# A change to a kernel

A Trainium2 kernel in raw Bass. Each change is traced through the code before it is run; then its result is given, and at the end why.

## The inputs

From the reference program:

~~~python
kernel_name = 'mk_seq_preln_d1_jaxref_r8_afb540'
_drawn_inputs = setup_inputs
def setup_inputs(seed: int=0):
    np.random.seed(seed)
    _w = jnp.asarray
    def _L0_attn_setup():
        import jax, jax.numpy as jnp
        import numpy as np
        DIM = 128
        HEADS = 16
        HEAD_DIM = 64
        key = jax.random.key(seed)
        ks = jax.random.split(key, 6)
        inner = HEADS * HEAD_DIM
        s = 0.02
        return {'x': jax.random.normal(ks[0], (2, 256, DIM), dtype=jnp.float32), 'Wq': jax.random.normal(ks[1], (DIM, inner), dtype=jnp.float32) * s, 'Wk': jax.random.normal(ks[2], (DIM, inner), dtype=jnp.float32) * s, 'Wv': jax.random.normal(ks[3], (DIM, inner), dtype=jnp.float32) * s, 'Wo': jax.random.normal(ks[4], (inner, DIM), dtype=jnp.float32) * s, 'bo': jax.random.normal(ks[5], (DIM,), dtype=jnp.float32) * s}
    _L0_attn_in = _L0_attn_setup()
    def _L0_ffn_setup():
        import jax, jax.numpy as jnp
        import numpy as np
        B, S, D_IN, D_OUT = (16, 512, 128, 128)
        ACT_BITS = 8
        QB = float(2 ** (ACT_BITS - 1) - 1)
        key = jax.random.key(seed)
        k1, k2, k3 = jax.random.split(key, 3)
        x = jax.random.normal(k1, (B, S, D_IN), dtype=jnp.float32)
        ternary_weight = jax.random.randint(k2, (D_OUT, D_IN), 0, 3, dtype=jnp.int32)
        bias = jax.random.normal(k3, (D_OUT,), dtype=jnp.float32)
        act_scale = (jnp.max(jnp.abs(x)) / QB).astype(jnp.float32)
        return {'x': x, 'ternary_weight': ternary_weight, 'bias': bias, 'act_scale': act_scale}
    _L0_ffn_in = _L0_ffn_setup()
    _d = {'L0_attn_x': _L0_attn_in['x'], 'L0_attn_Wq': _L0_attn_in['Wq'], 'L0_attn_Wk': _L0_attn_in['Wk'], 'L0_attn_Wv': _L0_attn_in['Wv'], 'L0_attn_Wo': _L0_attn_in['Wo'], 'L0_attn_bo': _L0_attn_in['bo'], 'L0_ffn_ternary_weight': _L0_ffn_in['ternary_weight'], 'L0_ffn_bias': _L0_ffn_in['bias'], 'L0_ffn_act_scale': _L0_ffn_in['act_scale']}
    _x0 = _d['L0_attn_x']
    _d['L0_attn_x'] = jax.random.normal(jax.random.fold_in(jax.random.key(seed), 1), (1, 2048, 128), dtype=_x0.dtype)
    del _x0
    return _d
def setup_inputs(seed=0):
    import zlib
    import numpy as np
    out = dict(_drawn_inputs(seed))
    spreads = {}
    factors = {'L0_attn_Wq': 8.0,
     'L0_attn_Wk': 8.0,
     'L0_attn_Wv': 4.546,
     'L0_attn_Wo': 4.562,
     'L0_attn_bo': 3.103}
    for name, (base, spread) in spreads.items():
        noise = np.random.default_rng([zlib.crc32(name.encode()), seed]).standard_normal(out[name].shape)
        drawn = base * np.exp(spread * noise) if base else spread * noise
        out[name] = jnp.asarray(drawn.astype(out[name].dtype))
    for name, factor in factors.items():
        out[name] = (out[name] * factor).astype(out[name].dtype)
    return out
~~~

## The kernel

This version passes the check below. Parts that the changes do not touch are left out, as marked.

~~~python
from contextlib import ExitStack
import numpy as np
import concourse.bass as bass
from concourse import mybir
F32 = mybir.dt.float32
F32R = mybir.dt.float32r
I32 = mybir.dt.int32
ALU = mybir.AluOpType
ACT = mybir.ActivationFunctionType
AX = mybir.AxisListType
P = 128
SEQ, DIM = 2048, 128
HEADS, HEAD = 16, 64
PAIRS = HEADS // 2
BLOCK = 512
BLOCKS = SEQ // BLOCK
TILES = SEQ // P
PER_BLOCK = BLOCK // P
UNITS = sum(PER_BLOCK * (b + 1) for b in range(BLOCKS))
ITEMS = 2 * UNITS
AHEAD = 44
RING = 5
FIRST = 8
SPLIT = 31
SHARED = {2, 3}
SMALLEST_N = 256
MASKED = -1e30
LOWEST = -3e38
SCALE = 1.0 / 8.0
EPS = 1e-5
QB = 127.0
ROUND = 1.5 * 2.0 ** 23
HI, LO = 0, 1
A, B = 0, 1
UNIT = [(b, j) for b in range(BLOCKS) for j in range(PER_BLOCK * (b + 1))]
ITEM = [(b, h, r, ch) for b in range(BLOCKS) for h in (A, B) for r in range(PER_BLOCK) for ch in range(b + 1)]
UNIT0 = [UNIT.index((b, 0)) for b in range(BLOCKS)]
ITEM_END = [max(k for k, it in enumerate(ITEM) if it[0] == b) + 1 for b in range(BLOCKS)]
FIRST_EVENTS = {
# ... lines 40 to 44 left out
}
EVENTS = {
    1: ("v", 0, 6), 2: ("sum", -1, 3), 4: ("out", -1, 3), 5: ("k", 1, 0), 6: ("sum", 0, 0), 8: ("shift", 0, 2),
    9: ("k", 1, 1), 10: ("v", 0, 7), 11: ("q", 1, 0), 12: ("out", 0, 0), 13: ("q", 1, 1), 14: ("sum", 0, 1),
    16: ("v", 1, 0), 17: ("k", 1, 2), 18: ("out", 0, 1), 19: ("shift", 0, 3), 20: ("v", 1, 1), 21: ("q", 1, 2),
    22: ("v", 1, 2), 24: ("v", 1, 3), 25: ("k", 1, 3), 26: ("sum", 0, 2), 28: ("v", 1, 4),
    29: ("q", 1, 3), 30: ("out", 0, 2), 31: ("shift", 1, 0), 32: ("shift", 1, 1), 33: ("v", 1, 5),
}
LAST_EVENTS = {
    27: ("qturn", 0, 0), 28: ("prod", 0, 0), 34: ("qturn", 0, 1), 36: ("prod", 0, 1), 46: ("qturn", 0, 2),
    48: ("prod", 0, 2), 49: ("qturn", 0, 3), 50: ("prod", 0, 3),
}
LAST_ROOTS = {18: (0,), 26: (1,), 34: (2,), 45: (3,)}
LAST_WORK = {
    16: ("measure", 0), 19: ("invert", 0), 21: ("measure", 1), 22: ("round", 0), 24: ("clip", 0), 27: ("invert", 1),
    29: ("round", 1), 31: ("clip", 1), 32: ("measure", 2), 35: ("invert", 2), 37: ("round", 2), 39: ("clip", 2),
    45: ("measure", 3), 46: ("invert", 3), 47: ("round", 3), 48: ("clip", 3),
}
LAST_HELP = {
    20: ("normalise", 0), 23: ("probe", 0), 28: ("normalise", 1), 30: ("probe", 1), 36: ("normalise", 2),
    38: ("probe", 2), 46: ("normalise", 3), 47: ("probe", 3),
}
PER_PAIR = {"k": BLOCKS, "q": BLOCKS, "v": TILES // 4, "shift": BLOCKS, "sum": BLOCKS, "out": BLOCKS,
            "qturn": 0, "prod": 0}
EVENT_KINDS = tuple(PER_PAIR)
BEFORE = [
    ("ln", 0), ("split", 0), ("stats", 1), ("turn", 0), ("stats", 2), ("k", 0), ("roots", 1), ("q", 0), ("v", 0),
    ("end", "k", 0), ("norm", 1), ("end", "q", 0), ("turn", 1), ("v", 1), ("k", 1), ("tw", 0), ("items", 0, 4),
    ("warm", 0), ("q", 1), ("items", 4, 8), ("end", "k", 1), ("turn", 2), ("shift", 0), ("end", "q", 1),
    ("turn", 3), ("k", 2), ("items", 8, 10), ("q", 2), ("items", 10, 12), ("end", "k", 2), ("unit", 0),
    ("items", 12, 14), ("v", 2), ("end", "q", 2), ("items", 14, 16), ("unit", 1), ("items", 16, 18), ("values", 0),
    ("items", 18, 20), ("v", 3), ("items", 20, 22), ("unit", 2), ("items", 22, 24), ("values", 1),
    ("items", 24, 26), ("shift", 1), ("unit", 3), ("items", 26, 28), ("k", 3), ("items", 28, 30), ("values", 2),
# ... lines 78 to 83 left out
EARLY_ITEMS = list(range(8))
FIRST_BANK = {("k", 0): "max_0", ("q", 0): "max_1", ("k", 1): "st_1b", ("q", 1): "o", ("q", 2): "o"}
BESIDE = [e for e in BEFORE if FIRST_BANK.get(e) == "o"]
POOL_HELPS = [e for e in BEFORE if e in [(kind, c) for kind in "kq" for c in range(2, BLOCKS)]]
class Pair:
    def __init__(self, index):
        self.index = index
    def __add__(self, n):
        return Pair(self.index + n)
    @property
    def parity(self):
        return self.index % 2
    @property
    def exists(self):
        return 0 <= self.index < PAIRS
    @property
    def is_first(self):
        return self.index == 0
    @property
    def is_last(self):
        return self.index == PAIRS - 1
    def count(self, per_pair, c):
        value = per_pair * self.index + c
        return value if value > 0 else None
def wait(eng, sem, value):
    if value is not None:
        eng.wait_ge(sem, value)
def at_step(pair, s):
    return (pair + 1, s - UNITS) if s >= UNITS else (pair, s)
def events_at(pair, s):
    now, u = at_step(pair, s)
    table = FIRST_EVENTS if now.is_first else EVENTS
    if u in table:
        kind, rel, arg = table[u]
        if (now + rel).exists and not (kind == "v" and (now + rel).parity):
            return [(kind, now + rel, arg)]
    if pair.is_last and s in LAST_EVENTS:
        kind, rel, arg = LAST_EVENTS[s]
        return [(kind, pair, arg)]
    return []
def items_at(pair, s):
    now, u = at_step(pair, s)
    found = []
    for k in (2 * u + AHEAD, 2 * u + AHEAD + 1):
        of, k = (now + 1, k - ITEMS) if k >= ITEMS else (now, k)
        if of.exists:
            found.append((of, k))
    return found
def first_column(b, j):
    return P * max(0, j - PER_BLOCK * b)
def build(nc, x, wq, wk, wv, wo, bo, tw, fbias, ascale, out):
    with ExitStack() as ctx:
        def sb(name, shape, dt=F32):
            return ctx.enter_context(nc.sbuf_tensor(name, shape, dt))
        def ps(name, shape):
            return ctx.enter_context(nc.psum_tensor(name, shape, F32))
        def sem(name):
            return ctx.enter_context(nc.semaphore(name))
        x_sb = sb("x_sb", [P, TILES, DIM])
# ... lines 143 to 146 left out
        wo_sb = [sb(f"wo_{i}", [P, DIM]) for i in range(2)]
# ... lines 148 to 152 left out
        probs = [sb(f"probs_{i}", [P, 2, BLOCK]) for i in range(RING)]
        acc = [sb(f"acc_{i}", [P, 2, BLOCK]) for i in range(2)]
# ... lines 155 to 158 left out
        o_raw = sb("o_raw", [P, BLOCK])
        o_norm = sb("o_norm", [P, BLOCK])
        rec = sb("rec", [P, BLOCK // 32])
        recip = sb("recip", [P, BLOCK])
        yT = sb("yT", [P, SEQ])
        ident = sb("ident", [P, P])
        mask_qk = sb("mask_qk", [P, P])
        ones = sb("ones", [P, HEAD])
# ... lines 167 to 178 left out
        st_ps = [ps(f"st_{i}", [P, 2, BLOCK]) for i in range(2)]
        max_ps = [ps(f"max_{i}", [P, BLOCK]) for i in range(2)]
        o_ps = ps("o_ps", [P, BLOCK])
        misc = ps("misc", [P, BLOCK])
# ... lines 183 to 206 left out
        filled = {k: sem(f"filled_{k}") for k in PER_PAIR}
        drained = {k: sem(f"drained_{k}") for k in PER_PAIR}
# ... lines 209 to 215 left out
        probs_done = sem("probs_done")
        diagonal_done = sem("diagonal_done")
        values_done = sem("values_done")
        acc_shared = sem("acc_shared")
        acc_pool = sem("acc_pool")
        o_copied = sem("o_copied")
# ... lines 222 to 230 left out
        ACC_POOL = [PER_BLOCK * (b + 1) - 1 for b in range(BLOCKS)]
        ACC_POOL0 = [sum(ACC_POOL[:b]) for b in range(BLOCKS)]
        ACC_POOL_PAIR = sum(ACC_POOL)
        QY_DMAS = 16 * 4
        def is_shared(pair, b):
            return b in SHARED or (pair.is_last and b == BLOCKS - 1)
        def shared_count(pair, b, n):
            blocks = [c for c in sorted(SHARED) if c < b]
            return pair.count(sum(ACC_POOL[c] for c in SHARED), sum(ACC_POOL[c] for c in blocks) + n)
        def acc_ready(eng, pair, b):
            if is_shared(pair, b):
                wait(eng, acc_shared, shared_count(pair, b, ACC_POOL[b]))
            wait(eng, acc_pool, pair.count(ACC_POOL_PAIR, ACC_POOL0[b] + ACC_POOL[b]))
        def wait_probs(eng, pair, u):
            b, j = UNIT[u]
            if j < PER_BLOCK * b:
                wait(eng, probs_done, pair.count(UNITS, u + 1))
            else:
                wait(eng, diagonal_done, pair.count(TILES, j + 1))
        def probs_summed(eng, pair, u):
            b, j = UNIT[u]
            if is_shared(pair, b):
                wait(eng, acc_shared, shared_count(pair, b, max(j, 1)))
            wait(eng, acc_pool, pair.count(ACC_POOL_PAIR, ACC_POOL0[b] + max(j, 1)))
        def normalise(eng, ts):
            for t in ts:
                ins = eng.tensor_scalar(xn[:, t, :], x_sb[:, t, :], mean_var[:, t, 0:1], inv[:, t:t + 1],
                                        ALU.subtract, ALU.mult)
            return ins
        def split_weights(eng, pair):
            wait(eng, wraw_in, pair.count(40, 40 if pair.parity else 48))
            wait(eng, filled["q"], pair.count(BLOCKS, 0))
            if not pair.parity:
                wait(eng, filled["v"], pair.count(TILES // 4, 0))
            n = slice(0, 2) if pair.parity else slice(0, 4)
            eng.tensor_copy(w_split[:, HI, n, :], w_raw[:, n, :]).then_inc(w_hi, 1)
            wait(eng, w_hi, pair.count(1, 1))
            eng.tensor_tensor(w_split[:, LO, n, :], w_raw[:, n, :], w_split[:, HI, n, :].bitcast(F32),
                              ALU.subtract).then_inc(w_done, 1)
        def lows(kind, pair, arg):
            at = slice(BLOCK * arg, BLOCK * (arg + 1))
            his = (kx if kind == "k" else qx)[pair.parity]
            to = ky[pair.parity] if kind == "k" else his
            a, b = (slice(0, HEAD), slice(HEAD, P)) if kind == "k" else (slice(HEAD, P), slice(0, HEAD))
            return ((to[A][a, at], his[A][0:HEAD, at].bitcast(F32), slice(0, HEAD)),
                    (to[B][b, at], his[B][HEAD:P, at].bitcast(F32), slice(HEAD, P)))
        def unit_before(pair, u, n):
            return (pair, u - n) if u >= n else (pair + -1, u - n + UNITS)
        def prev_event(pair, s):
            for t in range(s - 1, s - 1 - UNITS, -1):
                got = events_at(pair, t) if t >= 0 else events_at(pair + -1, t + UNITS)
                if got and got[0][0] not in ("qturn", "prod"):
                    return got[0]
        def before_prev(n):
            for e in reversed(BEFORE[:n]):
                if e[0] in EVENT_KINDS and FIRST_BANK.get(e) == FIRST_BANK.get(BEFORE[n]):
                    return e[0], Pair(0), e[1]
        def bank(kind, pair, arg):
            named = {"max_0": max_ps[0], "max_1": max_ps[1], "st_1b": st_ps[1][:, 1, :], "o": o_ps}
            return named[FIRST_BANK[kind, arg]] if pair.is_first and (kind, arg) in FIRST_BANK else misc
        def last_bank(kind, arg):
            if kind == "out":
                return o_ps if arg == BLOCKS - 1 else misc
            return max_ps[("qturn", "prod").index(kind)]
        def spare(e):
            n = POOL_HELPS.index(e)
            return yT[:, BLOCK * n:BLOCK * (n + 1)]
        def helped_tiles(b):
            return range(PER_BLOCK * b + (2 if b == BLOCKS - 1 else 0), PER_BLOCK * (b + 1))
        def item_bank(pair, k):
            if pair.is_first and k in EARLY_ITEMS:
                return (max_ps[0], max_ps[1], st_ps[0][:, 0, :], st_ps[0][:, 1, :])[k % 4], 4
            return max_ps[k % 2], 2
        def event_gone(pe, kind, pair, arg):
            if kind == "sum":
                wait(pe, o_scaled, pair.count(BLOCKS, arg + 1))
            elif pair.is_first and (kind, arg) in POOL_HELPS:
                pe.wait_ge(spare_full, POOL_HELPS.index((kind, arg)) + 1)
            else:
                wait(pe, drained[kind], pair.count(PER_PAIR[kind], arg + 1))
        block = ctx.enter_context(nc.Block())
        def all_steps(step):
            for n in range(PAIRS):
                for s in range(FIRST, FIRST + UNITS if n < PAIRS - 1 else max(LAST_EVENTS) + 2):
                    step(Pair(n), s)
        @block.sync
        def _(sp):
            def load_qkv(pair):
                for n, w in enumerate((wq, wk)):
                    sp.dma_start(w_raw[:, n, :], w.rearrange("k (n c) -> k n c", c=P)[:, pair.index, :]
                                 ).then_inc(wraw_in, 16)
                if not pair.parity:
                    sp.dma_start(w_raw[:, 2:4, :].rearrange("k n c -> k (n c)"),
                                 wv.rearrange("k (n c) -> k n c", c=2 * P)[:, pair.index // 2, :]).then_inc(wraw_in, 16)
            def move_v(pair):
                wait(sp, values_done, pair.count(UNITS, UNIT0[BLOCKS - 1] + 1))
                sp.dma_start(v_sb[1][:, :, :], xn[:, :, :]).then_inc(v_moved, 16)
            def load_wo(pair):
                sp.dma_start(wo_sb[pair.parity][:, :], wo.rearrange("(n p) d -> p n d", p=P)[:, pair.index, :]
                             ).then_inc(wo_in[pair.parity], 16)
            def double_k(pair, c):
                wait(sp, hi_done["k"], pair.count(2 * BLOCKS, 2 * c + 2))
                at = slice(BLOCK * c, BLOCK * (c + 1))
                ka, kb = kx[pair.parity]
                sp.dma_start(ka[HEAD:P, at].bitcast(F32), ka[0:HEAD, at].bitcast(F32)).then_inc(k_twice[c], 16)
                sp.dma_start(kb[0:HEAD, at].bitcast(F32), kb[HEAD:P, at].bitcast(F32)).then_inc(k_twice[c], 16)
# ... lines 337 to 392 left out
        def _(pe):
            def project(kind, pair, c):
                n = "qk".index(kind)
                at = slice(BLOCK * c, BLOCK * (c + 1))
                if c == 0:
                    wait(pe, w_done, pair.count(1, 1))
                to = bank(kind, pair, c)
                pe.matmul(to[:, :], w_split[:, HI, n, :], xT[HI][:, at], start=True, stop=False)
                pe.matmul(to[:, :], w_split[:, HI, n, :], xT[LO][:, at], start=False, stop=False)
                pe.matmul(to[:, :], w_split[:, LO, n, :], xT[HI][:, at], start=False, stop=True
                          ).then_inc(filled[kind], 1)
            def project_v(pair, n):
                if n == 0:
                    wait(pe, w_done, pair.count(1, 1))
                for half in range(2):
                    at = slice(P * (2 * n + half), P * (2 * n + half + 1))
                    to = misc[:, 2 * P * half:2 * P * (half + 1)]
                    w_hi2, w_lo2 = (w_split[:, part, 2:4, :].rearrange("p n c -> p (n c)") for part in (HI, LO))
                    pe.matmul(to, xT[HI][:, at], w_hi2, start=True, stop=False, skip_group_check=True)
                    pe.matmul(to, xT[HI][:, at], w_lo2, start=False, stop=False, skip_group_check=True)
                    mm = pe.matmul(to, xT[LO][:, at], w_hi2, start=False, stop=True, skip_group_check=True)
                mm.then_inc(filled["v"], 1)
            def event(kind, pair, arg, before):
                if kind in ("qturn", "prod"):
                    pe.wait_ge(max_taken, PAIRS * ITEMS)
                    wait(pe, drained[kind], arg or None)
                    if kind == "prod":
                        pe.wait_ge(drained["qturn"], arg + 1)
                elif before and not (kind == "out" and pair.is_last and arg == BLOCKS - 1):
                    event_gone(pe, *before)
                if kind in ("k", "q"):
                    project(kind, pair, arg)
                elif kind == "v":
                    project_v(pair, arg)
                elif kind == "shift":
                    wait(pe, row_max_done, pair.count(BLOCKS, arg + 1))
                    pe.transpose(misc[0:2 * PER_BLOCK, 0:P], row_max[arg % 2][:, :], ident[:, :]
                                 ).then_inc(filled["shift"], 1)
                elif kind == "sum":
                    acc_ready(pe, pair, arg)
                    pe.matmul(misc[0:HEAD, :], ones[:, :], acc[arg % 2][:, A, :], start=True, stop=True)
                    pe.matmul(misc[HEAD:P, :], ones[:, :], acc[arg % 2][:, B, :], start=True, stop=True
                              ).then_inc(filled["sum"], 1)
                elif kind == "out" and pair.is_last:
                    pe.wait_ge(drained["out"], BLOCKS * (PAIRS - 2) + arg + 1)
                    to = last_bank(kind, arg)
                    if arg == BLOCKS - 1:
                        pe.wait_ge(o_copied, BLOCKS * PAIRS)
                    for r in range(PER_BLOCK):
                        at = slice(P * r, P * (r + 1))
                        pe.matmul(to[:, at], yT[:, BLOCK * arg:BLOCK * (arg + 1)][:, at], ident[:, :],
                                  start=(r == 0), stop=False, skip_group_check=True)
                    pe.wait_ge(o_scaled, BLOCKS * (PAIRS - 1) + arg + 1)
                    if arg == 0:
                        wait(pe, wo_in[pair.parity], wo_loads(pair))
                    for r in range(PER_BLOCK):
                        at = slice(P * r, P * (r + 1))
                        mm = pe.matmul(to[:, at], o_norm[:, at], wo_sb[pair.parity][:, :], start=False, stop=True,
                                       skip_group_check=True)
                    mm.then_inc(filled["out"], 1)
                elif kind == "out":
                    wait(pe, o_scaled, pair.count(BLOCKS, arg + 1))
                    if arg == 0:
                        wait(pe, wo_in[pair.parity], wo_loads(pair))
                    pe.matmul(misc[:, :], wo_sb[pair.parity][:, :], o_norm[:, :], start=True, stop=True
                              ).then_inc(filled["out"], 1)
                elif kind == "qturn":
                    pe.wait_ge(quant_done, arg + 1)
                    for r in range(PER_BLOCK):
                        mm = pe.transpose(last_bank(kind, arg)[:, P * r:P * (r + 1)], quant[arg % 2][:, P * r:P * (r + 1)], ident[:, :])
                    mm.then_inc(filled[kind], 1)
                elif kind == "prod":
                    pe.wait_ge(twt_done, 1)
                    for r in range(PER_BLOCK):
                        mm = pe.matmul(last_bank(kind, arg)[:, P * r:P * (r + 1)], quantT[:, P * r:P * (r + 1)], twT[:, :],
                                       start=True, stop=True, skip_group_check=True)
                    mm.then_inc(filled[kind], 1)
            def wo_loads(pair):
                return 16 * (pair.index // 2 + 1)
            def item(pair, k):
                b, h, r, ch = ITEM[k]
                if h == A and r == 0 and ch == 0:
                    wait(pe, drained["q"], pair.count(BLOCKS, b + 1))
                    wait(pe, k_twice[b], pair.count(32, 32))
                to, ago = item_bank(pair, k)
# ... lines 478 to 482 left out
            def scores(pair, u):
                b, j = UNIT[u]
                if j == 0:
                    wait(pe, drained["k"], pair.count(BLOCKS, b + 1))
                    wait(pe, qy_in[b % 2], pair.count(2 * QY_DMAS, (b // 2 + 1) * QY_DMAS))
                of, v = unit_before(pair, u, 2)
# ... lines 489 to 491 left out
                for h in (A, B):
# ... lines 493 to 496 left out
                    mm = pe.matmul(to[:, c0:BLOCK], ky[pair.parity][h][:, keys], qy[b % 2][h][:, c0:BLOCK],
                                   start=False, stop=True, skip_group_check=True)
                mm.then_inc(scores_done, 1)
            def values(pair, u):
                b, j = UNIT[u]
                if j == 0:
                    if not pair.parity:
                        wait(pe, drained["v"], pair.count(TILES // 4, PER_BLOCK // 2 * (b + 1)))
                    elif b == 0:
                        wait(pe, v_moved, pair.count(8, 8))
                    wait(pe, o_copied, pair.count(BLOCKS, b))
                wait_probs(pe, pair, u)
                c0 = first_column(b, j)
                last = j == PER_BLOCK * (b + 1) - 1
                for h in (A, B):
                    mm = pe.matmul(o_ps[HEAD * h:HEAD * (h + 1), c0:BLOCK],
                                   v_sb[pair.parity][:, j, HEAD * h:HEAD * (h + 1)],
                                   probs[u % RING][:, h, c0:BLOCK], start=(j == 0), stop=last,
                                   skip_group_check=True)
                mm.then_inc(values_done, 1)
            pe.wait_ge(consts, 1)
            for n, e in enumerate(BEFORE):
                if e[0] == "turn":
                    c = e[1]
                    pe.wait_ge(xn_done, c + 1)
                    if c == 2:
                        pe.wait_ge(twt_done, 1)
                    elif c == 3:
                        pe.wait_ge(drained["k"], 2)
                    for r in range(PER_BLOCK):
                        mm = pe.transpose(st_ps[c // 2][:, c % 2, P * r:P * (r + 1)], xn[:, PER_BLOCK * c + r, :],
                                          ident[:, :])
                    mm.then_inc(xt_turned, 1)
                elif e[0] == "items":
                    pe.wait_ge(xlo_done, 2)
                    pe.wait_ge(drained["k"], 1)
                    for k in range(e[1], e[2]):
                        item(Pair(0), k)
# ... lines 535 to 551 left out
                elif e[0] == "tw":
                    pe.wait_ge(tw_done, 1)
                    pe.transpose(st_ps[1][:, 0, 0:P], tw_f[:, :], ident[:, :]).then_inc(twt_turned, 1)
            pe.wait_ge(consts, 4)
            def step(pair, s):
# ... lines 557 to 561 left out
                if now.exists:
                    scores(now, u)
                if not u % 2:
                    for of, k in found:
                        item(of, k)
                    for ago in (2, 1):
                        of, v = unit_before(now, u, ago)
                        if of.exists and (now.exists or u == 0):
                            values(of, v)
                for kind, of, arg in events_at(pair, s):
                    event(kind, of, arg, prev_event(pair, s))
            all_steps(step)
        @block.scalar
        def _(act):
            def event(kind, pair, arg):
                at = slice(BLOCK * arg, BLOCK * (arg + 1))
                if kind in ("k", "q"):
                    wait(act, filled[kind], pair.count(BLOCKS, arg + 1))
                    to = (kx if kind == "k" else qx)[pair.parity]
                    x = bank(kind, pair, arg)
                    act.copy(to[A][0:HEAD, at], x[0:HEAD, :]).then_inc(hi_done[kind], 1)
                    act.copy(to[B][HEAD:P, at], x[HEAD:P, :]).then_inc(hi_done[kind], 1)
                elif kind == "v":
                    wait(act, filled["v"], pair.count(TILES // 4, arg + 1))
                    tiles = slice(2 * arg, 2 * arg + 2)
                    both = misc.rearrange("p (t n c) -> p t n c", t=2, n=2)
                    act.copy(v_sb[0][:, tiles, :], both[:, :, 0, :])
                    wait(act, v_moved, pair.count(8, 0))
                    act.copy(xn[:, tiles, :], both[:, :, 1, :]).then_inc(drained["v"], 1)
                elif kind == "shift":
                    wait(act, qy_in[arg % 2], pair.count(2 * QY_DMAS, (arg // 2) * QY_DMAS))
                    wait(act, filled["shift"], pair.count(BLOCKS, arg + 1))
                    act.mul(shift[arg % 2][:, :], misc[0:2 * PER_BLOCK, 0:P], -1.0).then_inc(drained["shift"], 1)
                elif kind == "qturn":
                    act.wait_ge(filled["qturn"], arg + 1)
                    wait(act, filled["prod"], arg or None)
                    act.copy(quantT[:, :], last_bank(kind, arg)[:, :]).then_inc(drained["qturn"], 1)
            def take_root(ts, n):
                act.wait_ge(var_done, n)
                act.activation(root[:, ts], mean_var[:, ts, 1], ACT.Sqrt, bias=eps[:, :], scale=0.25
                               ).then_inc(root_done, 1)
            def help_normalise(b):
                act.wait_ge(inv_done, b + 1)
                for t in helped_tiles(b):
                    ins = act.activation(xn[:, t, :], x_sb[:, t, :], ACT.Identity, bias=drift[:, t:t + 1],
                                         scale=inv[:, t:t + 1])
                ins.then_inc(xn_helped, 1)
            def probe(b):
                act.wait_ge(round_done, b + 1)
                wait(act, quant_done, b or None)
                ts = slice(PER_BLOCK * b, PER_BLOCK * (b + 1))
                act.activation(unclipped[:, :], xn[:, ts, :].rearrange("p t d -> p (t d)"), ACT.Identity,
                               bias=unround[:, :], scale=scale_used[:, :]).then_inc(probe_done, 1)
# ... lines 615 to 624 left out
            def copy_out(pair, b):
                wait(act, values_done, pair.count(UNITS, UNIT0[b] + PER_BLOCK * (b + 1)))
                wait(act, o_scaled, pair.count(BLOCKS, b))
                act.copy(o_raw[:, :], o_ps[:, :]).then_inc(o_copied, 1)
            def unit(now, u):
                for b in range(BLOCKS):
                    of = now if b < BLOCKS - 1 else now + -1
                    if u == (UNIT0[b] + PER_BLOCK * (b + 1) + 1) % UNITS and of.exists:
                        copy_out(of, b)
                if now.exists:
                    exp(now, u)
# ... lines 636 to 673 left out
        def _(dve):
            def event(kind, pair, arg):
                at = slice(BLOCK * arg, BLOCK * (arg + 1))
                if kind in ("k", "q"):
                    for h, (to, hi, rows) in enumerate(lows(kind, pair, arg)):
                        wait(dve, hi_done[kind], pair.count(2 * BLOCKS, 2 * arg + h + 1))
                        ins = dve.tensor_tensor(to, bank(kind, pair, arg)[rows, :], hi, ALU.subtract)
                    ins.then_inc(drained[kind], 1)
                elif kind == "out":
                    wait(dve, filled["out"], pair.count(BLOCKS, arg + 1))
                    if pair.is_last:
                        add_attention(arg)
                    elif pair.index == PAIRS - 2:
                        dve.scalar_tensor_tensor(out=yT[:, at], in0=misc[:, :], scalar=bo_sb, in1=yT[:, at],
                                                 op0=ALU.add, op1=ALU.add).then_inc(drained["out"], 1)
                    else:
                        dve.tensor_tensor(yT[:, at], misc[:, :], yT[:, at], ALU.add).then_inc(drained["out"], 1)
                elif kind == "prod":
                    ts = slice(PER_BLOCK * arg, PER_BLOCK * (arg + 1))
                    dve.wait_ge(filled["prod"], arg + 1)
                    dve.tensor_tensor(xn[:, ts, :], last_bank(kind, arg).rearrange("p (t d) -> p t d", d=DIM), x_sb[:, ts, :],
                                      ALU.add).then_inc(drained["prod"], 1)
            def turn_sums(pair, b):
                wait(dve, filled["sum"], pair.count(BLOCKS, b + 1))
                dve.transpose(recip[:, :], misc[:, :]).then_inc(drained["sum"], 1)
            def invert_sums(pair, b):
                wait(dve, drained["sum"], pair.count(BLOCKS, b + 1))
                dve.reciprocal(rec[:, :], recip[:, 0:BLOCK:32]).then_inc(rec_done, 1)
            def spread_sums(pair, b):
                wait(dve, rec_done, pair.count(BLOCKS, b + 1))
                dve.transpose(misc[:, :], rec[:, :].rearrange("p (s o) -> p s o", o=1).to_broadcast(
                    (P, BLOCK // 32, 32))).then_inc(spread_done, 1)
            def divide(pair, b):
                wait(dve, spread_done, pair.count(BLOCKS, b + 1))
                wait(dve, o_copied, pair.count(BLOCKS, b + 1))
                wait(dve, filled["out"], pair.count(BLOCKS, b))
                dve.tensor_tensor(o_norm[:, :], o_raw[:, :], misc[:, :], ALU.mult).then_inc(o_scaled, 1)
            def item(pair, k):
                b, h, r, ch = ITEM[k]
# ... lines 713 to 723 left out
                                             in1=mask_qk[:, :], scale=1.0, scalar=LOWEST, op0=ALU.add, op1=ALU.max,
                                             accum_out=part_max[:, b, row, b + 1:b + 2]).then_inc(max_taken, 1)
                if k + 1 == ITEM_END[b]:
                    wait(dve, max_taken, pair.count(ITEMS, k + 1))
                    wait(dve, filled["shift"], pair.count(BLOCKS, b - 1))
                    dve.tensor_reduce(row_max[b % 2][:, :], part_max[:, b, :, 0:b + 2], AX.X, ALU.max
                                      ).then_inc(row_max_done, 1)
            def add_up_shared(pair, u):
                b, j = UNIT[u]
                if j == 0:
                    return
                c0 = first_column(b, j)
                to = acc[b % 2][:, B, :]
                wait_probs(dve, pair, u)
                if j == 1:
                    wait(dve, filled["sum"], pair.count(BLOCKS, b - 1))
                    dve.tensor_tensor(to, probs[(u - 1) % RING][:, B, :], probs[u % RING][:, B, :],
                                      ALU.add).then_inc(acc_shared, 1)
                else:
                    wait(dve, acc_shared, shared_count(pair, b, j - 1))
                    dve.tensor_tensor(to[:, c0:BLOCK], to[:, c0:BLOCK], probs[u % RING][:, B, c0:BLOCK],
                                      ALU.add).then_inc(acc_shared, 1)
            def unit(now, u):
                of, v = unit_before(now, u, 1)
                if of.exists and is_shared(of, UNIT[v][0]):
                    add_up_shared(of, v)
            steps = [0]
            def link(ins):
                steps[0] += 1
                ins.then_inc(chain, 1)
                dve.wait_ge(chain, steps[0])
            def add_stats(ts):
                for t in ts:
                    ins = dve.bn_stats(stats[:, t, :], x_sb[:, t, :])
                link(ins)
            def aggregate(ts):
                for t in ts:
                    ins = dve.bn_aggr(mean_var[:, t, :], stats[:, t, :])
                ins.then_inc(var_done, 1)
            def measure(ts):
                add_stats(ts)
                aggregate(ts)
# ... lines 766 to 774 left out
            def block_tiles(b):
                return range(PER_BLOCK * b, PER_BLOCK * (b + 1))
            def add_attention(b):
                ts = block_tiles(b)
                x2 = x_sb[:, ts.start:ts.stop, :]
                dve.tensor_tensor(x2, last_bank("out", b).rearrange("p (t d) -> p t d", d=DIM), x2, ALU.add
                                  ).then_inc(drained["out"], 1)
            def measure_again(b):
                dve.wait_ge(drained["out"], BLOCKS * (PAIRS - 1) + b + 1)
                measure(block_tiles(b))
                if b == BLOCKS - 1:
                    clear_quant(b)
            def invert_again(b):
                for n, bs in enumerate(bs for t, bs in sorted(LAST_ROOTS.items())):
                    if bs[0] == b:
                        ts = slice(PER_BLOCK * b, PER_BLOCK * (bs[-1] + 1))
                        invert_roots(range(ts.start, ts.stop), 2 + n + 1)
                        dve.scalar_tensor_tensor(out=drift[:, ts], in0=mean_var[:, ts, 0], scalar=-1.0,
                                                 in1=inv[:, ts], op0=ALU.mult, op1=ALU.mult
                                                 ).then_inc(inv_done, len(bs))
            def clear_quant(b):
                if b >= 2:
                    dve.wait_ge(filled["qturn"], b - 1)
                dve.wait_ge(w_done, PAIRS)
                dve.memset(quant[b % 2][:, :], 0.0)
            def round_off(b):
                ts = block_tiles(b)
                own = [t for t in ts if t not in helped_tiles(b)]
                def added(ts):
                    x = xn[:, ts[0]:ts[-1] + 1, :].rearrange("p t d -> p (t d)")
                    return dve.tensor_scalar(x, x, per_scale[:, :], ROUND, ALU.mult, ALU.add)
                if own:
                    link(normalise(dve, own))
                    added(own)
                else:
                    clear_quant(b)
                dve.wait_ge(xn_helped, b + 1)
                added(helped_tiles(b)).then_inc(round_done, 1)
                dve.wait_ge(round_done, b + 1)
            def clip(b):
                ts = block_tiles(b)
                xq = xn[:, ts.start:ts.stop, :].rearrange("p t d -> p (t d)")
                link(dve.tensor_scalar(clipped[:, :], xq, ROUND, QB, ALU.subtract, ALU.min))
                link(dve.tensor_scalar(clipped[:, :], clipped[:, :], -QB, scale_used[:, :], ALU.max, ALU.mult))
                link(dve.tensor_scalar(clipped[:, :], clipped[:, :], 1e4, -1e4, ALU.min, ALU.max))
                number = unclipped[:, :].bitcast(I32)
                dve.wait_ge(probe_done, b + 1)
                link(dve.tensor_tensor(number, unclipped[:, :], unclipped[:, :], ALU.is_equal))
                dve.copy_predicated(quant[b % 2][:, :], number, clipped[:, :]).then_inc(quant_done, 1)
                x2 = x_sb[:, ts.start:ts.stop, :]
                bias = fbias_sb[:, :].rearrange("p (o d) -> p o d", o=1).to_broadcast((P, PER_BLOCK, DIM))
                link(dve.tensor_tensor(x2, x2, bias, ALU.add))
            dve.memset(eps[:, :], EPS / 4)
            dve.memset(ones[:, :], 1.0)
            link(dve.memset(part_max[:, :, :, :], LOWEST))
            dve.memset(warm[:, :], 0.0).then_inc(dconsts, 1)
            for e in BEFORE:
                if e[0] == "ln" and e[1] == 0:
                    dve.wait_ge(x_in[0], 16)
# ... lines 834 to 891 left out
                    work, b = LAST_WORK.get(s, (None, None))
                    if work == "measure":
                        measure_again(b)
                    elif work == "invert":
                        invert_again(b)
                    elif work == "round":
                        round_off(b)
                    elif work == "clip":
                        clip(b)
            all_steps(step)
        @block.gpsimd
        def _(pool):
            did = [0]
            def link(ins):
                did[0] += 1
                ins.then_inc(pool_chain, 1)
                pool.wait_ge(pool_chain, did[0])
            link(pool.memset(ident[:, :], 0.0))
            pool.affine_select(out=ident[:, :], in_=ident[:, :], compare_op=ALU.not_equal, fill=1.0, base=0,
# ... lines 911 to 916 left out
            def constant_rows(i):
                link(pool.memset(qy[i][A][HEAD:P, :].bitcast(F32), 0.0))
                link(pool.memset(qy[i][B][0:HEAD, :].bitcast(F32), 0.0))
                link(pool.memset(ky[i][A][HEAD:P, :].bitcast(F32), 1.0))
                pool.memset(ky[i][B][0:HEAD, :].bitcast(F32), 1.0).then_inc(consts, 1)
            pool.wait_ge(w_done, 1)
            constant_rows(0)
# ... lines 924 to 926 left out
            link(pool.tensor_copy(tw_f[:, :], tw_i[:, :]))
            pool.tensor_scalar(tw_f[:, :], tw_f[:, :], -1.0, None, ALU.add).then_inc(tw_done, 1)
            pool.wait_ge(tw_done, 1)
            for c in range(2, BLOCKS):
# ... lines 931 to 936 left out
            def mask_diagonal(pair, u):
                b, j = UNIT[u]
                if j < PER_BLOCK * b:
                    return
                tile = probs[u % RING][:, :, first_column(b, j):first_column(b, j) + P]
                wait(pool, probs_done, pair.count(UNITS, u + 1))
                wait(pool, diagonal_done, pair.count(TILES, j))
                pool.affine_select(out=tile, in_=tile, compare_op=ALU.is_ge, fill=0.0, base=0,
                                   pattern=[[0, 2], [1, P]], channel_multiplier=-1).then_inc(diagonal_done, 1)
            def add_up(pair, u):
                b, j = UNIT[u]
                if j == 0:
                    return
                c0 = first_column(b, j)
                n = ACC_POOL0[b] + j
                wait_probs(pool, pair, u)
                heads = slice(A, B) if is_shared(pair, b) else slice(A, B + 1)
                to = acc[b % 2][:, heads, :]
                if j == 1:
                    wait(pool, filled["sum"], pair.count(BLOCKS, b - 1))
                    if c0:
                        pool.tensor_tensor(to[:, :, 0:c0], probs[(u - 1) % RING][:, heads, 0:c0],
                                           ones[:, 0:1].rearrange("p (h n) -> p h n", h=1).to_broadcast((P, 2, c0)),
                                           ALU.mult)
                    pool.tensor_tensor(to[:, :, c0:BLOCK], probs[(u - 1) % RING][:, heads, c0:BLOCK],
                                       probs[u % RING][:, heads, c0:BLOCK], ALU.add).then_inc(acc_pool, 1)
                else:
                    wait(pool, acc_pool, pair.count(ACC_POOL_PAIR, n - 1))
                    pool.tensor_tensor(to[:, :, c0:BLOCK], to[:, :, c0:BLOCK], probs[u % RING][:, heads, c0:BLOCK],
                                       ALU.add).then_inc(acc_pool, 1)
            for n, e in enumerate(BEFORE):
                if e[0] == "unit":
# ... lines 969 to 987 left out
            def step(pair, s):
                now, u = at_step(pair, s)
                if now.exists:
                    mask_diagonal(now, u)
                    add_up(now, u)
                if u == SPLIT and (now + 2).exists:
                    split_weights(pool, now + 2)
            all_steps(step)
_INS = ["L0_attn_x", "L0_attn_Wq", "L0_attn_Wk", "L0_attn_Wv", "L0_attn_Wo", "L0_attn_bo",
        "L0_ffn_ternary_weight", "L0_ffn_bias", "L0_ffn_act_scale"]
def kernel(**inputs):
# ... lines 999 to 1002 left out
    for name in _INS:
# ... lines 1004 to 1007 left out
        args.append(nc.dram_tensor(f"in_{name}", a.shape, mybir.dt.from_np(a.dtype), kind="ExternalInput").ap())
    args.append(nc.dram_tensor("out", (1, SEQ, DIM), F32, kind="ExternalOutput").ap())
# ... lines 1010 to 1012 left out
~~~

## The check

Each version is built for the chip and then run in the instruction-level simulator with its race detector on. The run must end, and the outputs must be finite and agree with the reference within bounds. A version can fail by a data race, a semaphore race, a deadlock, NaN or inf, wrong values, a read of memory that it has not written, or a refusal by the build. The simulator fills memory that was never written with NaN and refuses most reads of bytes that still belong to an earlier tile.

## Change 1, to the kernel above

~~~diff
--- before.py
+++ after.py
@@ -51,21 +51,24 @@
     29: ("q", 1, 3), 30: ("out", 0, 2), 31: ("shift", 1, 0), 32: ("shift", 1, 1), 33: ("v", 1, 5),
 }
 LAST_EVENTS = {
-    27: ("qturn", 0, 0), 28: ("prod", 0, 0), 34: ("qturn", 0, 1), 36: ("prod", 0, 1), 46: ("qturn", 0, 2),
-    48: ("prod", 0, 2), 49: ("qturn", 0, 3), 50: ("prod", 0, 3),
+    27: ("qturn", 0, 0), 28: ("prod", 0, 0), 34: ("qturn", 0, 1), 36: ("prod", 0, 1),
+    38: ("xturn", 0, 3), 41: ("heads", 0, 3), 42: ("qturn", 0, 2), 43: ("prod", 0, 2), 49: ("qturn", 0, 3),
+    50: ("prod", 0, 3),
 }
+LAST_ADDED = PER_BLOCK * BLOCKS - 3
 LAST_ROOTS = {18: (0,), 26: (1,), 34: (2,), 45: (3,)}
 LAST_WORK = {
     16: ("measure", 0), 19: ("invert", 0), 21: ("measure", 1), 22: ("round", 0), 24: ("clip", 0), 27: ("invert", 1),
     29: ("round", 1), 31: ("clip", 1), 32: ("measure", 2), 35: ("invert", 2), 37: ("round", 2), 39: ("clip", 2),
-    45: ("measure", 3), 46: ("invert", 3), 47: ("round", 3), 48: ("clip", 3),
+    43: ("measure", 3), 45: ("bias", 2), 46: ("invert", 3), 47: ("round", 3), 48: ("clip", 3),
 }
 LAST_HELP = {
     20: ("normalise", 0), 23: ("probe", 0), 28: ("normalise", 1), 30: ("probe", 1), 36: ("normalise", 2),
     38: ("probe", 2), 46: ("normalise", 3), 47: ("probe", 3),
 }
 PER_PAIR = {"k": BLOCKS, "q": BLOCKS, "v": TILES // 4, "shift": BLOCKS, "sum": BLOCKS, "out": BLOCKS,
-            "qturn": 0, "prod": 0}
+            "qturn": 0, "prod": 0, "xturn": 0, "sums": 0, "heads": 0}
+AT_THE_END = ("qturn", "prod", "heads")
 EVENT_KINDS = tuple(PER_PAIR)
 BEFORE = [
     ("ln", 0), ("split", 0), ("stats", 1), ("turn", 0), ("stats", 2), ("k", 0), ("roots", 1), ("q", 0), ("v", 0),
@@ -115,7 +118,10 @@
     table = FIRST_EVENTS if now.is_first else EVENTS
     if u in table:
         kind, rel, arg = table[u]
-        if (now + rel).exists and not (kind == "v" and (now + rel).parity):
+        of = now + rel
+        if of.is_last and arg == BLOCKS - 1 and kind in ("sum", "out"):
+            return []
+        if of.exists and not (kind == "v" and of.parity):
             return [(kind, now + rel, arg)]
     if pair.is_last and s in LAST_EVENTS:
         kind, rel, arg = LAST_EVENTS[s]
@@ -241,6 +247,12 @@
             if is_shared(pair, b):
                 wait(eng, acc_shared, shared_count(pair, b, ACC_POOL[b]))
             wait(eng, acc_pool, pair.count(ACC_POOL_PAIR, ACC_POOL0[b] + ACC_POOL[b]))
+        def added_up(pair, u):
+            b, j = UNIT[u]
+            return j > 0 and not (pair.is_last and b == BLOCKS - 1 and j > LAST_ADDED)
+        def acc_ready_to(eng, pair, j):
+            wait(eng, acc_shared, shared_count(pair, BLOCKS - 1, j))
+            wait(eng, acc_pool, pair.count(ACC_POOL_PAIR, ACC_POOL0[BLOCKS - 1] + j))
         def wait_probs(eng, pair, u):
             b, j = UNIT[u]
             if j < PER_BLOCK * b:
@@ -279,7 +291,7 @@
         def prev_event(pair, s):
             for t in range(s - 1, s - 1 - UNITS, -1):
                 got = events_at(pair, t) if t >= 0 else events_at(pair + -1, t + UNITS)
-                if got and got[0][0] not in ("qturn", "prod"):
+                if got and got[0][0] not in AT_THE_END:
                     return got[0]
         def before_prev(n):
             for e in reversed(BEFORE[:n]):
@@ -290,7 +302,7 @@
             return named[FIRST_BANK[kind, arg]] if pair.is_first and (kind, arg) in FIRST_BANK else misc
         def last_bank(kind, arg):
             if kind == "out":
-                return o_ps if arg == BLOCKS - 1 else misc
+                return misc
             return max_ps[("qturn", "prod").index(kind)]
         def spare(e):
             n = POOL_HELPS.index(e)
@@ -413,12 +425,22 @@
                     mm = pe.matmul(to, xT[LO][:, at], w_hi2, start=False, stop=True, skip_group_check=True)
                 mm.then_inc(filled["v"], 1)
             def event(kind, pair, arg, before):
+                if kind == "heads":
+                    pe.wait_ge(o_copied, BLOCKS * PAIRS)
+                    pe.wait_ge(probs_done, UNITS * PAIRS)
+                    for h in (A, B):
+                        rows = slice(HEAD * h, HEAD * (h + 1))
+                        for r in range(PER_BLOCK):
+                            at = slice(P * r, P * (r + 1))
+                            pe.matmul(st_ps[1][:, h, at], o_raw[rows, at], wo_sb[pair.parity][rows, :], start=True,
+                                      stop=True, skip_group_check=True).then_inc(filled["heads"], 1)
+                    return
                 if kind in ("qturn", "prod"):
                     pe.wait_ge(max_taken, PAIRS * ITEMS)
                     wait(pe, drained[kind], arg or None)
                     if kind == "prod":
                         pe.wait_ge(drained["qturn"], arg + 1)
-                elif before and not (kind == "out" and pair.is_last and arg == BLOCKS - 1):
+                elif before:
                     event_gone(pe, *before)
                 if kind in ("k", "q"):
                     project(kind, pair, arg)
@@ -436,8 +458,6 @@
                 elif kind == "out" and pair.is_last:
                     pe.wait_ge(drained["out"], BLOCKS * (PAIRS - 2) + arg + 1)
                     to = last_bank(kind, arg)
-                    if arg == BLOCKS - 1:
-                        pe.wait_ge(o_copied, BLOCKS * PAIRS)
                     for r in range(PER_BLOCK):
                         at = slice(P * r, P * (r + 1))
                         pe.matmul(to[:, at], yT[:, BLOCK * arg:BLOCK * (arg + 1)][:, at], ident[:, :],
@@ -456,6 +476,12 @@
                         wait(pe, wo_in[pair.parity], wo_loads(pair))
                     pe.matmul(misc[:, :], wo_sb[pair.parity][:, :], o_norm[:, :], start=True, stop=True
                               ).then_inc(filled["out"], 1)
+                elif kind == "xturn":
+                    pe.wait_ge(drained["out"], BLOCKS * (PAIRS - 1))
+                    for r in range(PER_BLOCK):
+                        at = slice(P * r, P * (r + 1))
+                        mm = pe.transpose(misc[:, at], yT[:, BLOCK * arg:BLOCK * (arg + 1)][:, at], ident[:, :])
+                    mm.then_inc(filled["xturn"], 1)
                 elif kind == "qturn":
                     pe.wait_ge(quant_done, arg + 1)
                     for r in range(PER_BLOCK):
@@ -514,6 +540,25 @@
                                    probs[u % RING][:, h, c0:BLOCK], start=(j == 0), stop=last,
                                    skip_group_check=True)
                 mm.then_inc(values_done, 1)
+            def end_sums(pair, part):
+                first, b = UNIT0[BLOCKS - 1], BLOCKS - 1
+                if part == 0:
+                    acc_ready_to(pe, pair, LAST_ADDED)
+                    pe.wait_ge(probs_done, UNITS * PAIRS - 1)
+                    for r in range(PER_BLOCK):
+                        for h in (A, B):
+                            pe.matmul(st_ps[0][:, 0, PER_BLOCK * h + r:PER_BLOCK * h + r + 1],
+                                      acc[b % 2][:, h, P * r:P * (r + 1)], ones[:, 0:1], start=(r == 0 and h == A),
+                                      stop=False, skip_group_check=True)
+                j = LAST_ADDED + 1 + part
+                wait_probs(pe, pair, first + j)
+                for r in range(j - PER_BLOCK * b, PER_BLOCK):
+                    for h in (A, B):
+                        mm = pe.matmul(st_ps[0][:, 0, PER_BLOCK * h + r:PER_BLOCK * h + r + 1],
+                                       probs[(first + j) % RING][:, h, P * r:P * (r + 1)], ones[:, 0:1], start=False,
+                                       stop=(part == 1), skip_group_check=True)
+                if part == 1:
+                    mm.then_inc(filled["sums"], 1)
             pe.wait_ge(consts, 1)
             for n, e in enumerate(BEFORE):
                 if e[0] == "turn":
@@ -568,6 +613,8 @@
                         of, v = unit_before(now, u, ago)
                         if of.exists and (now.exists or u == 0):
                             values(of, v)
+                            if of.is_last and v >= UNITS - 2:
+                                end_sums(of, v - (UNITS - 2))
                 for kind, of, arg in events_at(pair, s):
                     event(kind, of, arg, prev_event(pair, s))
             all_steps(step)
@@ -688,6 +735,26 @@
                                                  op0=ALU.add, op1=ALU.add).then_inc(drained["out"], 1)
                     else:
                         dve.tensor_tensor(yT[:, at], misc[:, :], yT[:, at], ALU.add).then_inc(drained["out"], 1)
+                elif kind == "xturn":
+                    ts = slice(PER_BLOCK * arg, PER_BLOCK * (arg + 1))
+                    dve.wait_ge(filled["xturn"], 1)
+                    dve.tensor_tensor(x_sb[:, ts, :], misc.rearrange("p (t d) -> p t d", d=DIM), x_sb[:, ts, :], ALU.add
+                                      ).then_inc(drained["xturn"], 1)
+                elif kind == "heads":
+                    dve.wait_ge(filled["sums"], 1)
+                    link(dve.reciprocal(rec[:, 0:2 * PER_BLOCK], st_ps[0][:, 0, 0:2 * PER_BLOCK]))
+                    dve.wait_ge(drained["xturn"], 1)
+                    for h in (A, B):
+                        for r in range(PER_BLOCK):
+                            x_t = x_sb[:, PER_BLOCK * arg + r, :]
+                            dve.wait_ge(filled["heads"], PER_BLOCK * h + r + 1)
+                            ins = dve.scalar_tensor_tensor(out=x_t, in0=st_ps[1][:, h, P * r:P * (r + 1)],
+                                                           scalar=rec[:, PER_BLOCK * h + r:PER_BLOCK * h + r + 1],
+                                                           in1=x_t, op0=ALU.mult, op1=ALU.add)
+                        if h == A:
+                            link(ins)
+                        else:
+                            ins.then_inc(drained["out"], 1)
                 elif kind == "prod":
                     ts = slice(PER_BLOCK * arg, PER_BLOCK * (arg + 1))
                     dve.wait_ge(filled["prod"], arg + 1)
@@ -730,7 +797,7 @@
                                       ).then_inc(row_max_done, 1)
             def add_up_shared(pair, u):
                 b, j = UNIT[u]
-                if j == 0:
+                if not added_up(pair, u):
                     return
                 c0 = first_column(b, j)
                 to = acc[b % 2][:, B, :]
@@ -821,6 +888,10 @@
                 dve.wait_ge(probe_done, b + 1)
                 link(dve.tensor_tensor(number, unclipped[:, :], unclipped[:, :], ALU.is_equal))
                 dve.copy_predicated(quant[b % 2][:, :], number, clipped[:, :]).then_inc(quant_done, 1)
+                if b != BLOCKS - 2:
+                    add_bias(b)
+            def add_bias(b):
+                ts = block_tiles(b)
                 x2 = x_sb[:, ts.start:ts.stop, :]
                 bias = fbias_sb[:, :].rearrange("p (o d) -> p o d", o=1).to_broadcast((P, PER_BLOCK, DIM))
                 link(dve.tensor_tensor(x2, x2, bias, ALU.add))
@@ -898,6 +969,8 @@
                         round_off(b)
                     elif work == "clip":
                         clip(b)
+                    elif work == "bias":
+                        add_bias(b)
             all_steps(step)
         @block.gpsimd
         def _(pool):
@@ -945,7 +1018,7 @@
                                    pattern=[[0, 2], [1, P]], channel_multiplier=-1).then_inc(diagonal_done, 1)
             def add_up(pair, u):
                 b, j = UNIT[u]
-                if j == 0:
+                if not added_up(pair, u):
                     return
                 c0 = first_column(b, j)
                 n = ACC_POOL0[b] + j
~~~

### Trace

1. The diff, hunk by hunk.
 - `LAST_EVENTS`: adds xturn at 38 and heads at 41, and moves qturn 2 from 46 to 42 and prod 2 from 48 to 43. `LAST_ADDED` is 13.
 - `LAST_WORK`: measure 3 moves to 43, and bias 2 is added at 45.
 - `PER_PAIR` and `AT_THE_END`: three new kinds, so new `filled`/`drained` semaphores.
 - `events_at`: an early `return []` for the last pair's block 3 sum and out.
 - `added_up`, `acc_ready_to`: limit the sums to j of at most 13 in the last block.
 - `prev_event`, `last_bank`: heads is skipped, and out always uses `misc`.
 - PE `event`: heads writes `st_ps[1]`, xturn writes `misc`, and the o_copied wait of the old block 3 out goes.
 - `end_sums`: PE column sums into `st_ps[0][:, 0, 0:8]`.
 - DVE: xturn and heads update `x_sb` block 3, and `rec` holds reciprocals.
 - `add_bias` is split out of `clip`, and `added_up` replaces the j tests on DVE and Pool.

2. Step range. UNITS = 4+8+12+16 = 40 and UNIT0 = [0, 4, 12, 24]. For Pair(7), `all_steps` runs s from 8 to `max(LAST_EVENTS) + 1` = 51. At s = 40 and above, `at_step` gives Pair(8) with u = s - 40.

3. Are the sums complete? `added_up` admits j = 1..13. At s = 40 the PE calls values for units 38 and 39, each followed at once by `end_sums`, with part 0 and then part 1. Part 0 uses j = 14, r = 2 and 3. Part 1 uses j = 15, r = 3. Masked tiles are awaited by `diagonal_done` at 7·16+15 and 7·16+16. `acc_ready_to` counts 13, and Pool's count for j = 13 is ACC_POOL0[3]+13. The j = 0 block is included by the j == 1 addition. All sixteen tiles are covered.

4. Are the has_written bits right in `st_ps[0][:, 0]`? Only r = 0, h = A has `start=True`. The Trainium skill's PSUM page says that this clears the bits of the bank, so the other seven columns overwrite first and then accumulate. The group is sound. The matmul shapes are K = 128, M = 128, N = 1, all F32.

5. Is `st_ps` free? Part 0 waits for `probs_done` 319, which is exp of unit 38. Heads waits for 320, which is exp of unit 39. The exact bank choice in `scores` is partly left out, but the wait on all 320 covers both banks for heads. For the sums, the two-unit look-back in `scores` fits two alternating buffers, with unit 38 in buffer 0.

6. Is xturn's use of `misc` safe? At s = 38, `prev_event` goes back past qturn and prod to u = 30, ("out", 0, 2). `event_gone` then waits for `drained["out"]` = 4·7+3 = 31. The explicit wait for 28 covers the yT writes of pair 6. DVE adds `misc` into `x_sb` tiles 12 to 15 after `filled["xturn"]`. No printed later event writes `misc`.

7. Do heads operands hold? `o_raw` rows 0–63 and 64–127 meet the same rows of `wo_sb`, so K = 64 from equal start partitions. The two heads go to different banks, `st_ps[1][:, 0]` and `st_ps[1][:, 1]`, so row tiles do not meet in a bank. `o_copied` ≥ 32 means `copy_out` of block 3 is done, and it waits for `values_done` 320 and `o_scaled` 31. The `rec` slice is 8 of 16 columns. Each DVE instruction has one PSUM tensor input.

8. Can DVE read a heads bank while PE still writes it? Each of the four matmuls per head increments `filled["heads"]`, and DVE waits only for `PER_BLOCK * h + r + 1`. At r = 0 it waits for 1 and reads columns 0:128 while PE may be writing columns 128:256 of the same bank and quadrants. Nothing orders those two. The bytes are disjoint, but the PSUM page of the Trainium skill calls simultaneous access to one bank and quadrant a collision. It needs the two to coincide in time; DVE arriving late, after its `sums` and `xturn` waits, would miss it. This is a live hazard.

9. Does every entry of LAST_EVENTS still get issued? `events_at` tests the table first. Trips for pair 7:
 - s = 28: u = 28 is ("v", 1, 4), Pair(8) does not exist, so control falls to LAST_EVENTS and prod 0 is issued.
 - s = 38: u = 38 is not in EVENTS, so xturn is issued.
 - s = 41: now = Pair(8), u = 1, ("v", 0, 6); Pair(8) does not exist, so heads is issued.
 - s = 42: now = Pair(8), u = 2, ("sum", -1, 3). `of` = Pair(7), `is_last` is true, arg = 3 and kind is "sum". The line `return []` is taken before `if pair.is_last and s in LAST_EVENTS`.
 - s = 43: u = 3 is not in EVENTS, so ("prod", 0, 2) is issued.
 - s = 44: u = 4 is ("out", -1, 3) and also returns empty, but LAST_EVENTS has nothing there.
 So ("qturn", 0, 2) at 42 is swallowed.

10. What follows from the lost qturn 2? PE takes its events from `for kind, of, arg in events_at(pair, s)`, so the transpose of quant block 2 is never put in its queue. `filled["qturn"]` was raised at 34 at latest, to 2. At s = 43, PE reaches prod 2. Its wait `pe.wait_ge(drained["qturn"], arg + 1)` asks for 3. The only printed increment of `drained["qturn"]` is ACT's qturn copy, one per event, after `filled["qturn"]` reaches arg + 1.

11. Could qturn 3 supply the third increment? It sits at s = 49, behind prod 2 in the PE's own queue. Even if ACT reached its qturn 3 copy early, it waits for `filled["qturn"]` ≥ 4, which PE cannot supply. PE is blocked for good, prod 2 is never written, and DVE's `filled["prod"]` wait for 3 blocks as well.

12. Remaining places. `add_bias(2)` at 45 follows clip 2 at 39, whose block 2 writes are in order. `measure_again(3)` waits for `drained["out"]` 32, which heads supplies as the 32nd. Its `clear_quant(3)` waits for `filled["qturn"]` 2, which is met. The hidden DVE lines that call `turn_sums` and `divide` are left out and no claim rests on them.

13. Weighing. Two faults stand: the unordered bank sharing of step 8, met slightly earlier but needing PE and DVE to coincide on disjoint columns, and the missing qturn 2, which stops PE at prod 2 on every schedule. The certain one ranks first, so the forecast is a run that never ends, with a reported bank conflict in heads as the main alternative.

Verdict before the run: it deadlocks (chance of passing: 3 in 100).

### Result

The version failed with a data race.

~~~text
PsumBankConflict: PSUM bank conflict (core 0): DVE READ(st_1) and the earlier PE WRITE(st_1) both use PSUM bank 2, partitions 0-31, and nothing orders them: the earlier instruction is PE instruction #3145 and engine DVE is only synchronized with PE instructions through #3142.
Prior Instruction I-5454 :  PE Matmult out=[dt.float32@st_1_set+384:[[1024, 128], [1, 128]]] in=[dt.float32@wo_1_set:[[128, 64], [1, 128]], dt.float32@o_raw_set+384:[[512, 64], [1, 128]]] start_tensor_calc=True stop_tensor_calc=True tile_size=(64, 128) tile_position=(0, 0)  update:S[filled_heads]++1
Current Instruction I-10829 : DVE TensorScalarPtr wait:S[filled_heads]>=1 out=[dt.float32@x_sb_set+1536:[[2048, 128], [1, 128]]] in=[dt.float32@st_1_set:[[1024, 128], [1, 128]], dt.float32@rec_set:[[16, 128], [1, 1]], dt.float32@x_sb_set+1536:[[2048, 128], [1, 128]]] op0=AluOpType.mult reverse0=False op1=AluOpType.add reverse1=False apply_transpose=False is_tensor_scalar_addr=False is_scalar_tensor_tensor=True is_tensor_tensor_scan=False negate_second_output=False 
~~~

## Trying a fix

Step 8's fault: DVE I-10829 waits `filled_heads` ≥ 1, synchronized through PE #3142, while write #3145 (I-5454, `st_1`+384) shares bank 2. Each head must await its fourth matmul. Step 9's swallowed `qturn` 2 also needs mending, as does `add_bias(2)`, placed after `prod` 2.

~~~diff
--- before.py
+++ after.py
@@ -61,5 +61,5 @@
     16: ("measure", 0), 19: ("invert", 0), 21: ("measure", 1), 22: ("round", 0), 24: ("clip", 0), 27: ("invert", 1),
     29: ("round", 1), 31: ("clip", 1), 32: ("measure", 2), 35: ("invert", 2), 37: ("round", 2), 39: ("clip", 2),
-    43: ("measure", 3), 45: ("bias", 2), 46: ("invert", 3), 47: ("round", 3), 48: ("clip", 3),
+    42: ("bias", 2), 43: ("measure", 3), 46: ("invert", 3), 47: ("round", 3), 48: ("clip", 3),
 }
 LAST_HELP = {
@@ -120,7 +120,6 @@
         kind, rel, arg = table[u]
         of = now + rel
-        if of.is_last and arg == BLOCKS - 1 and kind in ("sum", "out"):
-            return []
-        if of.exists and not (kind == "v" and of.parity):
+        replaced = of.is_last and arg == BLOCKS - 1 and kind in ("sum", "out")
+        if of.exists and not replaced and not (kind == "v" and of.parity):
             return [(kind, now + rel, arg)]
     if pair.is_last and s in LAST_EVENTS:
@@ -748,5 +747,5 @@
                         for r in range(PER_BLOCK):
                             x_t = x_sb[:, PER_BLOCK * arg + r, :]
-                            dve.wait_ge(filled["heads"], PER_BLOCK * h + r + 1)
+                            dve.wait_ge(filled["heads"], PER_BLOCK * (h + 1))
                             ins = dve.scalar_tensor_tensor(out=x_t, in0=st_ps[1][:, h, P * r:P * (r + 1)],
                                                            scalar=rec[:, PER_BLOCK * h + r:PER_BLOCK * h + r + 1],
~~~

Counts 4 and 8 end each head's bank writes before DVE reads it; head B uses another bank. Falling through at 42 restores `qturn` 2 and the third `drained["qturn"]`. `prod` 2 reads `x_sb` from step 43 on, so bias at 42 precedes it and follows `clip` 2 at 39. The left-out dispatch and the left-out calls of `turn_sums` and `divide` remain the main risk. Chance of passing: 77 in 100.

The patched version passed the check.

The run confirms the three hunks together, none of them alone; the patched version was not run on a chip. Waits for 4 and 8 cure the race. They give up overlap within a head, while head A's reads may still overlap head B's matmuls. "placed after `prod` 2" guesses at DVE lines left out: the tables show 43 and 45, not when DVE handles `prod` 2. Moving the bias to 42 gives up its place after measure 3.

## Why change 1 failed

The deciding rule is in the Trainium skill's PSUM page and in the message: PSUM is guarded by bank and 32-partition quadrant, so disjoint columns do not help. Before the change, block 3's product ended in one `mm.then_inc(filled["out"], 1)` after its last matmul, so the increment that DVE awaited followed all the writes to the bank.

On a chip, a TensorE write overlapping a VectorE read there raises `PSUM_COLLISION` and mostly gives wrong data, so the overlap would do harm. The timing on a chip was not run.

The trace in hindsight. Step 8 found the fault. Step 13 then misranked it by assuming that the race is reported only if "PE and DVE to coincide", while the hang "stops PE at prod 2 on every schedule". The checker asks whether a wait orders the two accesses, as "nothing orders them" says, and none does on any schedule.

Order would also have shown it: heads is at s = 41, the swallowed qturn at 42, and prod 2 blocks PE at 43. Step 13 itself conceded that the race is "met slightly earlier". The late DVE of step 8 need not come about: PE issues the sums before heads, and heads still waits for `o_copied`, so DVE can already be at the heads wait.

The second fault, in steps 9 to 11, holds up in the printed code, though the failing run stopped before it and no run showed it alone. The patched version lacks it: `and not replaced` lets control fall through to `LAST_EVENTS`, so qturn 2 at 42 is issued. Step 12 checked `add_bias(2)` at 45 only against clip 2. The result of prod 2 also needs the bias in `x_sb` first, and the DVE lines that would settle that order are left out. So the run does not show whether moving the bias to 42 was needed.

To carry over. When one PSUM bank is filled by several matmuls with a semaphore increment each, check that every write to that bank and quadrant is ordered before or after the read, not just the write of the columns read. A missing order is reported at the first such pair, even if a certain hang stands later in the program.
